# A change to a kernel

A Trainium2 kernel in raw Bass. Each change is traced through the code before it is run; then its result is given, and at the end why.

## The inputs

From the reference program:

~~~python
kernel_name = 'mk_xattn_ffn_d1_seqx_r8_32c9e2'
~~~

The reference program's inputs, by name, type and shape:

~~~text
x: float32 [8, 256, 128]
ctx_1024: float32 [8, 64, 128]
L0_xattn_Wq: float32 [128, 128]
L0_xattn_bq: float32 [128]
L0_xattn_Wk: float32 [128, 128]
L0_xattn_bk: float32 [128]
L0_xattn_Wv: float32 [128, 128]
L0_xattn_bv: float32 [128]
L0_xattn_Wo: float32 [128, 128]
L0_xattn_bo: float32 [128]
L0_ffn_norm1_w: float32 [128]
L0_ffn_norm2_w: float32 [128]
L0_ffn_Wq: float32 [128, 128]
L0_ffn_Wdkv: float32 [64, 128]
L0_ffn_Wuk: float32 [128, 64]
L0_ffn_Wuv: float32 [128, 64]
L0_ffn_Wo: float32 [128, 128]
L0_ffn_ln_g: float32 [64]
L0_ffn_ln_b: float32 [64]
L0_ffn_gate_w: float32 [4, 128]
L0_ffn_gate_b: float32 [4]
L0_ffn_W1: float32 [4, 512, 128]
L0_ffn_b1: float32 [4, 512]
L0_ffn_W2: float32 [4, 128, 512]
L0_ffn_b2: float32 [4, 128]
~~~

## The kernel

This version passes the check below. Parts that the changes do not touch are left out, as marked.

~~~python
from contextlib import ExitStack
import concourse.bass as bass
import numpy as np
from concourse import mybir
F32 = mybir.dt.float32
F16 = mybir.dt.float16
BF16 = mybir.dt.bfloat16
I32 = mybir.dt.int32
ALU = mybir.AluOpType
ACT = mybir.ActivationFunctionType
AX_X = mybir.AxisListType.X
P = 128
B, T, D = 8, 256, 128
S = 64
TT = T // P
NT = B * TT
PAIRS = B // 2
LN_EPS, RMS_EPS = 1e-5, 1e-6
TOPK = 11
WARM = 8
GAIN = 64.0
LOWEST = -3.0e38
WKT, WVT, WQB, WO, BKV, CTX, BO = 0, 128, 256, 385, 513, 515, 1027
PACK1 = BO + D
H, DH, L = 16, 8, 64
SCALE = float(DH) ** -0.5
SROWS = 4 * DH + 1
RING = 4
CHUNK = 2 * (T + P)
UNITS = H // 2
MAXU = 3 * H // 4
WQ, WQR, WDKV, WOF, N1, N2, ROPE = 0, 128, 256, 320, 448, 449, 450
WUK, WUKR, WUV, LNG, LNB = 962, 1090, 1218, 1346, 1347
PACK2 = 1348
E, HID = 4, 512
HK = HID // P
REGION = TT * B + 1
SLOTS = NT + E - 1
RING3 = 4
ROW = 2 * D + 1
NOWHERE = 2 * NT * P
W1, TOKEN, B1, W2 = 0, 2048, 2065, 2081
PACK3 = W2
GATE, N2ROW, GB, RANK, EDGE, SLOT, SLOTP, B2 = 0, 512, 640, 644, 648, 712, 731, 750
PACK4 = B2 + E * D
def build(nc, x, pack1, dft_x, dft_k, inv, pack2, pack3, pack4, sorted_rows, out):
    with ExitStack() as ctx:
        def sb(name, shape, dt=F32):
            return ctx.enter_context(nc.sbuf_tensor(name, shape, dt))
        def sem(name):
            return ctx.enter_context(nc.semaphore(name))
        PS = ctx.enter_context(nc.psum_tensor("PS", [P, 8, 512], F32))
        X = sb("X", [P, NT, D])
        XB = sb("XB", [P, NT, D])
        XN = sb("XN", [P, NT, D])
# ... lines 56 to 78 left out
        def tiles(a, par, g):
            return a[:].rearrange("p (g a c h) d -> p g c a (h d)", a=2, c=2, h=TT)[:, g, par]
# ... lines 81 to 102 left out
        vst = sb("vst", [P, 2, TT, H, P])
# ... lines 104 to 111 left out
        EX = [PS[:, 2 * n:2 * n + 2, :].rearrange("p a b -> p (a b)") for n in range(2)]
        AV = PS[:, 6, :]
        def blocks(a, first):
            return bass.AP(a.tensor, a.offset + first, [list(a.ap[0]), [P * H // 2, 2 * TT], [P + DH, H // 2], [1, DH]])
        MISC = PS[:, 7, :]
        def tile_of(a, b, t=0, n=1):
            return a[:].rearrange("p n d -> p (n d)")[:, bass.ds(b * T + t * P, n * P)]
        ones_ok, ones_in = sem("ones_ok"), sem("ones_in")
        settled = sem("settled")
        w3 = sb("w3", [P, PACK3])
        w4 = sb("w4", [P, PACK4])
        tri = sb("tri", [P, P], BF16)
        onesb = sb("onesb", [P, P], BF16)
        blank = sb("blank", [P, ROW])
        rows = sb("rows", [P, 2, TT, ROW])
        sq = sb("sq", [P, TT, P], BF16)
        ssq = sb("ssq", [P, TT])
        sqe = sb("sqe", [P, TT])
        rr = sb("rr", [P, TT])
        dot = sb("dot", [P, TT, E, D], BF16)
        logit = sb("logit", [P, TT, E])
        lead = sb("lead", [P, TT, 1])
        tied = sb("tied", [P, TT, E])
        hit = sb("hit", [P, TT, E], BF16)
        cum = sb("cum", [P, E], BF16)
        place = sb("place", [P, TT, E])
        pos = sb("pos", [P, 2, TT], I32)
        pad_at = sb("pad_at", [1, E], I32)
        full = sb("full", [1, E, NT])
        count = sb("count", [1, E])
        ends = sb("ends", [1, E])
        beyond = sb("beyond", [1, SLOTS, E])
        skip = sb("skip", [1, SLOTS, E])
        shift = sb("shift", [1, E])
        base = sb("base", [1, SLOTS])
        chosen = sb("chosen", [1, SLOTS])
        slot_row = sb("slot_row", [1, SLOTS], I32)
        slot_b = sb("slot_b", [1, SLOTS], I32)
        slot_h = sb("slot_h", [1, SLOTS], I32)
        w1h = [sb(f"w1h{c}", [P, E * P], F16) for c in range(HK)]
        w1l = [sb(f"w1l{c}", [P, E * P], F16) for c in range(HK)]
        second = [sb(f"second{c}", [P, E * D]) for c in range(HK)]
        yh = sb("yh", [P, 2, P], F16)
        yl = sb("yl", [P, 2, P], F16)
        late, used = vst[:].rearrange("p a t h c -> p (a t h c)"), 0
        def view(*shape):
            nonlocal used
            n = int(np.prod(shape))
            used += n
            names = "abc"[:len(shape)]
            dims = {c: m for c, m in zip(names, shape)}
            return late[:, used - n:used].rearrange(f"p ({' '.join(names)}) -> p {' '.join(names)}", **dims)
        srt = view(RING3, ROW)
        hT3, res, fin = view(2, HK, P), view(2, D), view(2, D)
        where = sb("where", [P, 2], I32)
        w3_in, w3_ok, w4_in, w4_ok, blank_ok = (sem(n) for n in ("w3_in", "w3_ok", "w4_in", "w4_ok", "blank_ok"))
        ssq_ok, sqe_ok, rr_ok, xs_ok, rows_ok, logit_ok, choice, hit_ok, place_pe, place_ok, pos_ok, cum_ok = (
            sem(n) for n in ("ssq_ok", "sqe_ok", "rr_ok", "xs_ok", "rows_ok", "logit_ok", "choice", "hit_ok",
                             "place_pe", "place_ok", "pos_ok", "cum_ok"))
        sent, pad_in = [sem("sent0"), sem("sent1")], sem("pad_in")
        total_pe, table, slots_ok = sem("total_pe"), sem("table"), sem("slots_ok")
        srt_in = [sem(f"srt_in{k}") for k in range(RING3)]
        yT_pe, yh_ok, yl_ok, hid_pe, out_pe, res_ok, where_ok, fin_ok, w1_halves = (sem(n) for n in (
            "yT_pe", "yh_ok", "yl_ok", "hid_pe", "out_pe", "res_ok", "where_ok", "fin_ok", "w1_halves"))
        second_in = sem("second_in")
        relu_ok = [sem("relu_ok0"), sem("relu_ok1")]
        put = [sem("put0"), sem("put1")]
        w2_in, ids, w2_ok = sem("w2_in"), sem("ids"), sem("w2_ok")
        a_stats, a_aggr, a_eps, a_rstd, hs_ok, xn1_ok = (sem(n) for n in (
            "a_stats", "a_aggr", "a_eps", "a_rstd", "hs_ok", "xn1_ok"))
        prep_pe, hT_sb, q_tmp, q_sum, q_hi, q_ok = (sem(n) for n in (
            "prep_pe", "hT_sb", "q_tmp", "q_sum", "q_hi", "q_ok"))
        lat_sb, l_stats, l_aggr, l_eps, l_rstd, latn_ok, latT_sb = (sem(n) for n in (
            "lat_sb", "l_stats", "l_aggr", "l_eps", "l_rstd", "latn_ok", "latT_sb"))
        k_tmp, k_sum, k_hi, k_ok, v_sb = (sem(n) for n in ("k_tmp", "k_sum", "k_hi", "k_ok", "v_sb"))
        stack_in, m_in = sem("stack_in"), [sem("m_in0"), sem("m_in1")]
        max_pe, max_ok, m_pe, m_neg = sem("max_pe"), sem("max_ok"), sem("m_pe"), sem("m_neg")
        sc_pe, exp_ok, mask_ok, av_pe = sem("sc_pe"), sem("exp_ok"), sem("mask_ok"), sem("av_pe")
        rec_ok, attn_ok, fin_pe, x2_ok, vst_ok = (sem(n) for n in (
            "rec_ok", "attn_ok", "fin_pe", "x2_ok", "vst_ok"))
        av_sb, nbias_ok = sem("av_sb"), sem("nbias_ok")
        x_in = [sem(f"x_in{c}") for c in range(4)]
        w1_in, fx_in, fk_in, iv_in = sem("w1_in"), sem("fx_in"), sem("fk_in"), sem("iv_in")
        stats_a, stats_b, var_eps, rstd_ok, xn_ok, xb_ok = (sem(n) for n in (
            "stats_a", "stats_b", "var_eps", "rstd_ok", "xn_ok", "xb_ok"))
        consts, bias_rows = sem("consts"), sem("bias_rows")
        fold_pe, fold_sb, kqv_pe, kqv_sb = sem("fold_pe"), sem("fold_sb"), sem("kqv_pe"), sem("kqv_sb")
        kdft_pe, kdft_sb, xdft_pe, prod_ok, cross_ok = (sem(n) for n in (
            "kdft_pe", "kdft_sb", "xdft_pe", "prod_ok", "cross_ok"))
        mean_pe, topk, mean_exp_in, mean_exp, soft_ok, x1_pe, x1_ok = (sem(n) for n in (
            "mean_pe", "topk", "mean_exp_in", "mean_exp", "soft_ok", "x1_pe", "x1_ok"))
        circ_in = [sem(f"circ_in{b}") for b in range(B)]
        block = ctx.enter_context(nc.Block())
        def table_of(eng, table, first, n, most):
            return nc.values_load_multi_w_load_instructions(
                table[0:1, bass.ds(first, n)], engines=[eng.engine], min_val=0, max_val=most,
                skip_runtime_bounds_check_because="the table's entries are made from counts of tokens")[1]
        def hidden_tile(c):
            return w3[:, W1:W1 + E * HID].rearrange("p (e c k) -> p e c k", e=E, c=HK)[:, :, c]
        def by_expert(a):
            return a[:].rearrange("p (e k) -> p e k", e=E)
        def group(q, ahead):
            return RING3 + ahead if not isinstance(q, int) or q == 0 else SLOTS % RING3
        def later(s, n):
            return not isinstance(s, int) or s + n < SLOTS
        def has(b):
            return not isinstance(b, int) or 0 <= b < B
        def steps(eng, first, last):
            for i in range(first, 2):
                yield i, i % 2
            with eng.Fori(1, 3) as pair:
                yield 2 * pair, 0
                yield 2 * pair + 1, 1
            for i in range(6, last + 1):
                yield i, i % 2
        def slots(eng):
            for k in range(RING3):
                yield 0, k
            with eng.Fori(1, SLOTS // RING3) as q:
                for k in range(RING3):
                    yield q, k
            for k in range(SLOTS % RING3):
                yield SLOTS // RING3, k
        def early(i):
            return isinstance(i, int) and i < 0
        def wait(eng, s, value):
            if not isinstance(value, int) or value > 0:
                eng.wait_ge(s, value)
        def settle(eng, b):
            if not isinstance(b, int):
                eng.sem_inc(settled, 1)
        def stack(sp, b, par):
            wait(sp, sc_pe, UNITS * (b - 1))
            settle(sp, b)
            for n, done, dst in ((0, q_ok, qs), (1, k_ok, ks)):
                sp.wait_ge(done, b + 1)
                settle(sp, b)
                for c in range(4):
                    part = c // 2 if n == 0 else c % 2
                    sp.dma_start(dst[DH * c:DH * c + DH, par, :, :], parts[:, n, part, :]).then_inc(stack_in, 16)
        def m_row(sp, b, par, half):
            sp.wait_ge(m_neg, 2 * b + half + 1)
            settle(sp, b)
            wait(sp, sc_pe, UNITS * (b - 1))
            settle(sp, b)
            sp.dma_start(qs[4 * DH:SROWS, par, 8 * half:8 * half + 8, :], mneg[:, half, :]).then_inc(m_in[half], 16)
        def pad(eng, half):
            eng.wait_ge(slots_ok, 1)
            for at in table_of(eng, pad_at, half * E // 2, E // 2, (REGION * E - 1) * P):
                eng.dma_start(sorted_rows[bass.ds(at, P)], blank[:]).then_inc(pad_in, 16)
        @block.sync
        def _(sp):
# ... lines 264 to 275 left out
            for n in range(E - 1):
                at = (REGION * E + n) * P
                sp.dma_start(sorted_rows[at:at + P], blank[:]).then_inc(pad_in, 16)
            for i, par in steps(sp, -2, 8):
                if has(i + 1):
# ... lines 281 to 290 left out
            for q, k in slots(sp):
                s = RING3 * q + k
                at = sp.value_load(slot_row[0:1, bass.ds(s, 1)], min_val=0, max_val=(REGION * E + E - 2) * P)
                if not isinstance(q, int) or q:
                    sp.wait_ge(yT_pe, s - RING3 + 1)
                    sp.wait_ge(res_ok, s - RING3 + 1)
                    sp.wait_ge(where_ok, s - RING3 + 1)
                sp.dma_start(srt[:, k, :], sorted_rows[bass.ds(at, P)]).then_inc(srt_in[k], 16)
            for n in range(2):
                sp.wait_ge(put[n], 16 * ((SLOTS + 1 - n) // 2))
        def negate(act, b, half):
            act.wait_ge(m_pe, 2 * b + half + 1)
            wait(act, m_in[half], 16 * b)
            act.activation(mneg[:, half, :], MISC[0:H // 2, 0:T], ACT.Copy, scale=-1.0).then_inc(m_neg, 1)
        def high_half(act, b, n, total, high):
            act.wait_ge(total, b + 1)
            wait(act, stack_in, 128 * b)
            act.activation(parts[:, n, 0, :], qk[:], ACT.Copy).then_inc(high, 1)
        def scaled(act, b):
            act.wait_ge(nbias_ok, b + 1)
            wait(act, prep_pe, 6 * b - 5)
            settle(act, b)
            for t in range(TT):
                act.activation(hs[:, t, :], tile_of(X, b, t), ACT.Identity, bias=nbias[:, 1, t:t + 1],
                               scale=ars[:, 1, t:t + 1]).then_inc(hs_ok, 1)
# ... lines 316 to 335 left out
        def _(act):
# ... lines 337 to 341 left out
            for c in range(HK):
                act.dma_start(second[c][:], pack3[:, W2 + E * D * c:W2 + E * D * (c + 1)]).then_inc(second_in, 16)
            act.dma_start(w4[:], bass.AP(pack4.tensor, pack4.offset, [[0, P], [1, PACK4]])).then_inc(w4_in, 16)
            for n in range(4):
                act.wait_ge(kdft_pe, n + 1)
# ... lines 347 to 406 left out
            def high_features(s, par):
                act.wait_ge(yT_pe, s + 1)
                wait(act, hid_pe, 2 * s - 2)
                act.activation(yh[:, par, :], PS[:, 0, 0:P], ACT.Copy).then_inc(yh_ok, 1)
            def relus(s, par, at):
                act.wait_ge(hid_pe, 2 * s + 1)
                wait(act, out_pe, s - 1)
                settle(act, s)
                for c in range(HK // 2):
                    act.activation(hT3[:, par, c], PS[:, 1 + 2 * par, P * c:P * c + P], ACT.Relu,
                                   bias=w3[:, B1:B1 + E * HK][:, bass.ds(at, HK)][:, c:c + 1]).then_inc(relu_ok[0], 1)
            act.wait_ge(slots_ok, 4)
            columns = table_of(act, slot_h, 0, 1, HK * (E - 1))
# ... lines 420 to 430 left out
        def mask(pool, n, u):
            p = probs[:, u % RING, :]
            pool.wait_ge(exp_ok, n + 1)
            settle(pool, n)
            for blocks in (p[:, 0:2 * T].rearrange("p (h q) -> p h q", h=2)[:, :, 0:P],
                           p[:, 2 * T:CHUNK].rearrange("p (h q) -> p h q", h=2)):
                pool.affine_select(out=blocks, in_=blocks, compare_op=ALU.is_ge, fill=0.0, base=0,
                                   pattern=[[0, 2], [1, P]], channel_multiplier=-1).then_inc(mask_ok, 1)
        @block.gpsimd
        def _(pool):
# ... lines 441 to 456 left out
            for c in range(4):
                pool.wait_ge(stats_b, 4 * (c + 1))
                pool.tensor_scalar(rstd[:, 4 * c:4 * c + 4, 0:1], mv[:, 4 * c:4 * c + 4, 1:2], 1e-5, None,
                                   ALU.add).then_inc(var_eps, 1)
                pool.wait_ge(var_eps, c + 1)
                pool.tensor_tensor(rstd[:, 4 * c:4 * c + 4, 1:2], rstd[:, 4 * c:4 * c + 4, 0:1],
                                   half[:, 0:4].rearrange("p (a b) -> p a b", b=1), ALU.pow).then_inc(rstd_ok, 1)
            pool.wait_ge(w1_in, 16)
            for c in range(4):
                pool.wait_ge(x_in[c], 16)
                for t in range(4 * c, 4 * c + 4):
                    pool.tensor_tensor(XB[:, t, :], X[:, t, :], w1[:, BO:BO + D], ALU.add).then_inc(xb_ok, 1)
            pool.memset(tri[:], 1.0).then_inc(w4_ok, 1)
            pool.memset(onesb[:], 1.0).then_inc(w4_ok, 1)
# ... lines 471 to 477 left out
            pool.wait_ge(w3_in, 16)
            pool.tensor_copy(blank[:, 2 * D:ROW], w3[:, TOKEN + NT:TOKEN + NT + 1]).then_inc(blank_ok, 1)
            pool.tensor_scalar(w3[:, W1:W1 + E * HID], w3[:, W1:W1 + E * HID], w2[:, N2:N2 + 1], GAIN,
                               ALU.mult, ALU.mult).then_inc(w3_ok, 1)
            pool.tensor_scalar(w3[:, B1:B1 + E * HK], w3[:, B1:B1 + E * HK], GAIN, None, ALU.mult).then_inc(w3_ok, 1)
            pool.wait_ge(w4_in, 16)
            gate = w4[:, GATE:GATE + E * D].rearrange("p (e d) -> p e d", e=E)
            pool.tensor_tensor(gate, gate, w4[:, N2ROW:N2ROW + D].rearrange("p (e d) -> p e d", e=1).broadcast_to(
                [P, E, D]), ALU.mult).then_inc(w4_ok, 1)
            for c in range(HK):
                pool.wait_ge(w1_halves, HK + c)
                pool.tensor_tensor(by_expert(w1l[c]), hidden_tile(c), by_expert(w1h[c]), ALU.subtract).then_inc(
                    w1_halves, 1)
            for i, par in steps(pool, -2, 9):
                for u in range(UNITS):
                    if has(i):
                        mask(pool, UNITS * i + u, u)
                    if (u == 0 and has(i + 2) and not (early(i) and has(i + 1))) or (u == 3 and early(i) and not has(i + 1)):
                        b = i + 2 if u == 0 else i + 3
                        pool.wait_ge(a_aggr, TT * (b + 1))
                        wait(pool, hs_ok, TT * b)
                        wait(pool, xn1_ok, TT * b)
                        settle(pool, b)
                        pool.tensor_scalar(aeps[:, 0, :], amv[:, :, 1], LN_EPS, None, ALU.add).then_inc(a_eps, 1)
                        pool.tensor_scalar(aeps[:, 1, :], amv[:, :, 1], 1.0 + RMS_EPS, LN_EPS * RMS_EPS,
                                           ALU.mult, ALU.add).then_inc(a_eps, 1)
                        pool.wait_ge(a_eps, 2 * b + 2)
                        pool.tensor_tensor(ars[:], aeps[:], half[:, 0:2 * TT].rearrange("p (a b) -> p a b", b=TT),
                                           ALU.pow).then_inc(a_rstd, 1)
                    if u == 4 and has(i + 2):
                        b = i + 2
                        pool.wait_ge(l_aggr, TT * (b + 1))
                        wait(pool, latn_ok, TT * b)
                        settle(pool, b)
                        pool.tensor_scalar(leps[:], lmv[:, :, 1], LN_EPS, None, ALU.add).then_inc(l_eps, 1)
                        pool.wait_ge(l_eps, b + 1)
                        pool.tensor_tensor(lrs[:], leps[:], half[:, 0:TT], ALU.pow).then_inc(l_rstd, 1)
                    if u == (7 if has(i) else 0) and has(i - 1):
                        b = i - 1
                        pool.wait_ge(ssq_ok, TT * b + TT)
                        wait(pool, rr_ok, b)
                        settle(pool, b)
                        pool.tensor_scalar(sqe[:], ssq[:], 1.0 / D, RMS_EPS, ALU.mult, ALU.add).then_inc(sqe_ok, 1)
                        pool.wait_ge(sqe_ok, b + 1)
                        wait(pool, rows_ok, TT * b)
                        settle(pool, b)
                        pool.tensor_tensor(rr[:], sqe[:], half[:, 0:TT], ALU.pow).then_inc(rr_ok, 1)
                    if u == (7 if has(i) else 0) and has(i - 1):
                        b, n = i - 1, 1 - par
                        pool.wait_ge(x2_ok, b + 1)
                        wait(pool, sent[n], 16 * (b - n))
                        settle(pool, b)
                        for t in range(TT):
                            pool.tensor_tensor(rows[:, n, t, D:2 * D], tile_of(X, b, t), tile_of(XN, b, t),
                                               ALU.add).then_inc(xs_ok, 1)
                        pool.tensor_copy(rows[:, n, :, 2 * D], w3[:, bass.ds(TT * b + TOKEN, TT)]).then_inc(xs_ok, 1)
                    if u == (6 if has(i) else 4) and has(i - 2):
                        b = i - 2
                        pool.wait_ge(pos_ok, b + 1)
                        pool.wait_ge(xs_ok, (TT + 1) * (b + 1))
                        settle(pool, b)
                        for t in range(TT):
                            pool.indirect_dma_start(sorted_rows, bass.IndirectOffsetOnAxis(ap=pos[:, par, t:t + 1], axis=0),
                                                    rows[:, par, t, :], None).then_inc(sent[par], 16)
            pool.wait_ge(slots_ok, 4)
            def residual(q, k):
                s, par = RING3 * q + k, k % 2
                at = pool.value_load(slot_b[0:1, bass.ds(s, 1)], min_val=0, max_val=D * (E - 1))
                pool.wait_ge(srt_in[k], 16 * (q + 1))
                wait(pool, fin_ok, s - 1)
                settle(pool, s)
                pool.tensor_tensor(res[:, par, :], srt[:, k, D:2 * D], w4[:, B2:B2 + E * D][:, bass.ds(at, D)],
                                   ALU.add).then_inc(res_ok, 1)
            residual(0, 0)
            for q, k in slots(pool):
                s, par = RING3 * q + k, k % 2
                if not isinstance(s, int) or s + 1 < SLOTS:
                    residual(q + (k + 1) // RING3, (k + 1) % RING3)
                pool.wait_ge(fin_ok, s + 1)
                settle(pool, s)
                pool.indirect_dma_start(out.rearrange("b t d -> (b t) d"),
                                        bass.IndirectOffsetOnAxis(ap=where[:, par:par + 1], axis=0), fin[:, par, :],
                                        None, bounds_check=NT * P - 1, oob_is_err=False).then_inc(put[par], 16)
        def scores(pe, b, par, u):
            n = UNITS * b + u
            if u == 0:
                pe.wait_ge(m_in[0], 16 * (b + 1))
            if u == 4:
                pe.wait_ge(m_in[1], 16 * (b + 1))
            wait(pe, exp_ok, n - 1)
            for j in range(2):
                pe.matmul(EX[u % 2][:, T * j:T * j + T], ks[:, par, 2 * u + j, 0:P],
                          qs[:, par, 2 * u + j, :], start=True, stop=True)
            for j in range(2):
                ins = pe.matmul(EX[u % 2][:, 2 * T + P * j:2 * T + P * j + P], ks[:, par, 2 * u + j, P:T],
                                qs[:, par, 2 * u + j, P:T], start=True, stop=True)
            ins.then_inc(sc_pe, 1)
        def weigh(pe, b, par, u):
            n = UNITS * b + u
            pe.wait_ge(mask_ok, 2 * n + 2)
            if u == 0:
                wait(pe, av_sb, b)
                pe.wait_ge(v_sb, b + 1)
            for j in range(2):
                h = 2 * u + j
                out = AV[:, T * (h // 8):T * (h // 8) + T]
                pe.matmul(out, vst[:, par, 0, h, :], probs[:, u % RING, T * j:T * j + T], start=(h % 8 == 0),
                          stop=False, skip_group_check=True)
                ins = pe.matmul(out[:, P:T], vst[:, par, 1, h, :], probs[:, u % RING, 2 * T + P * j:2 * T + P * j + P],
                                start=False, stop=(h % 8 == 7), skip_group_check=True)
            ins.then_inc(av_pe, 1)
        def maxima(pe, b, par, v):
            n = MAXU * b + v
            if v == 0:
                pe.wait_ge(stack_in, 128 * (b + 1))
            wait(pe, max_ok, n - 1)
            bank = PS[:, 4 + v % 2, :]
            g, r = v // 3, v % 3
            rows = 4 * DH
            if r < 2:
                for j in range(2):
                    h = 4 * g + 2 * r + j
                    pe.matmul(bank[:, T * j:T * j + T], qs[0:rows, par, h, P:T], ks[0:rows, par, h, :],
                              start=(j == 0), stop=False, skip_group_check=True)
                ins = pe.matmul(bank.rearrange("p (h k) -> p h k", h=2)[:, :, P:T], identb[:], causal[:, 0:2, :],
                                start=False, stop=True, skip_group_check=True)
            else:
                for j in range(4):
                    h = 4 * g + j
# ... lines 607 to 611 left out
        def turn_maxima(pe, b, par, half):
# ... lines 613 to 617 left out
            elif has(b + 1):
                pe.wait_ge(k_tmp, b + 2)
            else:
                pe.wait_ge(m_neg, 2 * b + 1)
            for t in range(TT):
                ins = pe.transpose(MISC[0:H // 2, P * t:P * t + P], mx[:, par, t, 8 * half:8 * half + 8], ident[:])
            ins.then_inc(m_pe, 1)
        def finish(pe, b):
# ... lines 626 to 630 left out
            elif has(b + 1):
                pe.wait_ge(m_neg, 2 * b + 4)
            else:
                pe.wait_ge(place_ok, b - 1)
            for t in range(TT):
# ... lines 636 to 653 left out
        def values(pe, b):
            pe.wait_ge(k_tmp, b + 1)
            wait(pe, m_neg, 2 * b)
            for t in range(TT):
                ins = pe.matmul(MISC[:, P * t:P * t + P], latT[:, P * t:P * t + P], w2[0:L, WUV:WUV + P],
                                start=True, stop=True)
            ins.then_inc(prep_pe, 1)
# ... lines 661 to 696 left out
        def _(pe):
# ... lines 698 to 784 left out
            def turn_rows(q, k):
                s = RING3 * q + k
                pe.wait_ge(srt_in[k], 16 * (q + 1))
                wait(pe, yl_ok, s)
                pe.transpose(PS[:, 0, 0:P], srt[:, k, 0:D], ident[:]).then_inc(yT_pe, 1)
            def hidden(s, par, c, at):
                o = PS[:, 1 + 2 * par + c // 2, P * (c % 2):P * (c % 2) + P]
                high, low = w1h[c][:, bass.ds(at, P)], w1l[c][:, bass.ds(at, P)]
                pe.matmul(o, high, yh[:, par, :], start=True, stop=False)
                pe.matmul(o, high, yl[:, par, :], start=False, stop=False)
                ins = pe.matmul(o, low, yh[:, par, :], start=False, stop=True)
                if c % 2:
                    ins.then_inc(hid_pe, 1)
            pe.wait_ge(slots_ok, 4)
            pe.wait_ge(w1_halves, 2 * HK)
            pe.wait_ge(second_in, 16 * HK)
            weights = table_of(pe, slot_b, 0, 2, D * (E - 1))
            for s in range(3):
# ... lines 803 to 807 left out
            for q, k in slots(pe):
# ... lines 809 to 812 left out
                pe.wait_ge(relu_ok[1], 2 * s + 2)
                wait(pe, fin_ok, s - 1)
                if later(s, 2):
                    pe.wait_ge(yl_ok, s + 3)
# ... lines 817 to 825 left out
        def norm(dve, c):
            dve.wait_ge(rstd_ok, c + 1)
            for t in range(4 * c, 4 * c + 4):
                dve.tensor_scalar(XN[:, t, :], X[:, t, :], mv[:, t, 0:1], rstd[:, t, 1:2],
                                  ALU.subtract, ALU.mult).then_inc(xn_ok, 1)
        def rotate(dve, b, filled, tmp, total):
            dve.wait_ge(prep_pe, filled)
            dve.tensor_tensor(rope[:], MISC, w2[:, ROPE:ROPE + 512], ALU.mult).then_inc(tmp, 1)
            dve.wait_ge(tmp, b + 1)
            dve.tensor_tensor(qk[:], rope[:, 0:T], rope[:, T:2 * T], ALU.add).then_inc(total, 1)
            dve.wait_ge(total, b + 1)
        def low_half(dve, b, n, high, done):
            wait(dve, stack_in, 128 * b)
            dve.wait_ge(high, b + 1)
            dve.tensor_tensor(parts[:, n, 1, :], qk[:], parts[:, n, 0, :], ALU.subtract).then_inc(done, 1)
        def prep_dve(dve, b, u):
# ... lines 842 to 848 left out
            if u == 1:
# ... lines 850 to 852 left out
                dve.scalar_tensor_tensor(out=nbias[:], in0=amv[:, :, 0:1].rearrange("p t a -> p a t").broadcast_to(
                    [P, 2, TT]), scalar=-1.0, in1=ars[:], op0=ALU.mult, op1=ALU.mult).then_inc(nbias_ok, 1)
            if u == 4:
                dve.wait_ge(lat_sb, b + 1)
# ... lines 857 to 864 left out
            if u == 5:
                dve.wait_ge(l_rstd, b + 1)
                for t in range(TT):
                    dve.tensor_scalar(latn[:, t, :], lat[:, t, :], lmv[:, t, 0:1], lrs[:, t:t + 1],
                                      ALU.subtract, ALU.mult).then_inc(latn_ok, 1)
            if u == 7:
                rotate(dve, b, 6 * b + 5, k_tmp, k_sum)
        def normalize(dve, b, parts_of):
            for c in parts_of:
                dve.wait_ge(av_sb, b + 1)
                dve.reciprocal(rec[:, P * c:P * c + P], avs[P // 2:P, P * c:P * c + P]).then_inc(rec_ok, 1)
            for c in parts_of:
                dve.wait_ge(rec_ok, 4 * b + c + 1)
                wait(dve, fin_pe, b)
                n, at = c // 2, P * (c % 2)
                dve.tensor_tensor(attnT[64 * n:64 * n + 64, at:at + P], avs[0:P // 2, P * c:P * c + P],
                                  rec[:, P * c:P * c + P], ALU.mult).then_inc(attn_ok, 1)
        def row_max(dve, b, par, v):
            dve.wait_ge(max_pe, MAXU * b + v + 1)
            bank = PS[:, 4 + v % 2, :]
            g, r = v // 3, v % 3
            if r < 2:
                dve.tensor_reduce(mx[:, par, 1, 4 * g + 2 * r:4 * g + 2 * r + 2],
                                  bank.rearrange("p (h k) -> p h k", h=2), AX_X, ALU.max).then_inc(max_ok, 1)
            else:
                dve.tensor_reduce(mx[:, par, 0, 4 * g:4 * g + 4],
                                  bank.rearrange("p (h k) -> p h k", h=4), AX_X, ALU.max).then_inc(max_ok, 1)
        def score(dve, b, par):
            dve.wait_ge(rows_ok, TT * b + TT)
            for t in range(TT):
                for e in range(E):
                    dve.scalar_tensor_tensor(out=dot[:, t, e], in0=rows[:, par, t, 0:D], scalar=1.0,
                                             in1=w4[:, GATE + D * e:GATE + D * e + D], op0=ALU.mult, op1=ALU.mult,
                                             accum_out=logit[:, t, e:e + 1]).then_inc(logit_ok, 1)
        def choose(dve, b):
            row = lambda at: w4[:, at:at + E].rearrange("p (t e) -> p t e", t=1).broadcast_to([P, TT, E])
            dve.wait_ge(logit_ok, TT * E * (b + 1))
            dve.tensor_tensor(logit[:], logit[:], row(GB), ALU.add).then_inc(choice, 1)
            dve.wait_ge(choice, 5 * b + 1)
            dve.tensor_reduce(lead[:], logit[:], AX_X, ALU.max).then_inc(choice, 1)
            dve.wait_ge(choice, 5 * b + 2)
            dve.tensor_tensor(tied[:], logit[:], lead[:].broadcast_to([P, TT, E]), ALU.is_equal).then_inc(choice, 1)
            dve.wait_ge(choice, 5 * b + 3)
            dve.tensor_tensor(tied[:], tied[:], row(RANK), ALU.mult).then_inc(choice, 1)
            dve.wait_ge(choice, 5 * b + 4)
            dve.tensor_reduce(lead[:], tied[:], AX_X, ALU.max).then_inc(choice, 1)
# ... lines 911 to 913 left out
        def rank(dve, b, par):
            dve.wait_ge(place_pe, b + 1)
            dve.tensor_tensor(place[:], MISC[:, 0:TT * E].rearrange("p (t e) -> p t e", t=TT), hit[:],
                              ALU.mult).then_inc(place_ok, 1)
            dve.wait_ge(hit_ok, b + 1)
            for t in range(TT):
                wait(dve, cum_ok, TT * b + t)
                dve.tensor_tensor(cum[:], cum[:], hit[:, t, :], ALU.add).then_inc(cum_ok, 1)
            dve.wait_ge(place_ok, b + 1)
            with nc.allow_low_precision(reason="row numbers are whole"):
                dve.tensor_reduce(pos[:, par, :].rearrange("p (t e) -> p t e", e=1), place[:], AX_X,
                                  ALU.add).then_inc(pos_ok, 1)
        @block.vector
        def _(dve):
            for c in range(4):
# ... lines 929 to 941 left out
                if c == 1:
# ... lines 943 to 946 left out
                    for n in range(PAIRS):
                        dve.wait_ge(kqv_pe, n + 1)
                        dve.tensor_tensor(kqv[:, n, :], PS[:, n, 0:257], biasbc[:], ALU.add).then_inc(kqv_sb, 1)
                if c > 1:
                    norm(dve, c - 1)
# ... lines 952 to 957 left out
            for n in range(4):
                dve.wait_ge(xdft_pe, n + 1)
                dve.wait_ge(kdft_sb, n + 1)
                dve.tensor_tensor(prod[:, n, :], PS[:, n, :], kd[:, n, :], ALU.mult).then_inc(prod_ok, 1)
                dve.wait_ge(prod_ok, n + 1)
                dve.tensor_reduce(cross[:, n % 2, :, n // 2:n // 2 + 1], prod[:, n, :].rearrange("p (a b) -> p a b", b=P),
                                  AX_X, ALU.add).then_inc(cross_ok, 1)
            dve.wait_ge(w2_in, 16)
            dve.tensor_scalar(w2[:, WQ:WDKV + L], w2[:, WQ:WDKV + L], w2[:, N1:N1 + 1], None,
                              ALU.mult).then_inc(w2_ok, 1)
            dve.wait_ge(ids, 3)
            dve.tensor_copy(identb[:], ident[:]).then_inc(w2_ok, 1)
# ... lines 970 to 974 left out
            dve.wait_ge(topk, 3)
            dve.tensor_scalar(tot[:, 0:1], top[:, 0:1], -1.0, None, ALU.mult).then_inc(topk, 1)
            dve.match_replace(work[:, 0, :], top[:, 0:8], mean[:], LOWEST).then_inc(topk, 1)
            dve.wait_ge(topk, 5)
# ... lines 979 to 985 left out
            dve.scalar_tensor_tensor(out=work[:, 0, :], in0=work[:, 0, :], scalar=0.99 * LOWEST, in1=work[:, 1, :],
                                     op0=ALU.is_le, op1=ALU.mult, accum_out=tot[:, 1:2]).then_inc(topk, 1)
            dve.wait_ge(topk, 9)
            dve.reciprocal(tot[:, 2:3], tot[:, 1:2]).then_inc(topk, 1)
            dve.wait_ge(topk, 10)
            dve.tensor_scalar(soft[:].rearrange("p (a b) -> p a b", a=2), work[:, 0:1, :].broadcast_to([B, 2, T]),
                              tot[:, 2:3], None, ALU.mult).then_inc(soft_ok, 1)
            dve.wait_ge(xb_ok, NT)
            for n in range(4):
                par, g = n % 2, n // 2
                dve.wait_ge(x1_pe, 4 * g + 3 + par)
                dve.tensor_tensor(tiles(X, par, g), PS[:, 2 * par + g, :].rearrange("p (a d) -> p a d", d=T),
                                  tiles(XB, par, g), ALU.add).then_inc(x1_ok, 1)
                if n == 0:
                    dve.wait_ge(x1_ok, 1)
# ... lines 1001 to 1005 left out
            for i, par in steps(dve, -2, 9):
                for u in range(UNITS):
                    if u == (5 if has(i) else 1) and has(i - 1):
                        b = i - 1
                        dve.wait_ge(fin_pe, b + 1)
                        dve.wait_ge(xn1_ok, TT * (b + 1))
                        dve.tensor_tensor(tile_of(XN, b, 0, TT), MISC[:, 0:T], tile_of(XN, b, 0, TT),
                                          ALU.add).then_inc(x2_ok, 1)
                    if has(i + 2) and u == 0 and not early(i):
                        prep_dve(dve, i + 2, 0)
                    if has(i - 1) and not has(i) and u == 0:
                        normalize(dve, i - 1, range(4))
                    if u == 0 and has(i - 2):
                        score(dve, i - 2, par)
                    if u == (0 if has(i) else 2) and has(i - 2):
                        choose(dve, i - 2)
                    if has(i + 2) and u == 1 and not early(i):
                        prep_dve(dve, i + 2, 1)
                    if u == 3 and has(i + 3) and not has(i + 1):
                        prep_dve(dve, i + 3, 0)
                    if has(i - 1) and has(i) and 1 <= u <= 4:
                        normalize(dve, i - 1, [u - 1])
                    if has(i + 2) and u >= 2:
                        prep_dve(dve, i + 2, u)
                    if u == 6 and has(i + 3) and not has(i + 1):
                        prep_dve(dve, i + 3, 1)
                    if u == (5 if has(i) else 3) and has(i - 2):
                        rank(dve, i - 2, par)
                    if u == 7 and has(i + 2) and not has(i):
                        low_half(dve, i + 2, 1, k_hi, k_ok)
                    if u >= 2 and has(i + 1):
# ... lines 1037 to 1043 left out
            flat_of = lambda a: a.rearrange("p (e n) -> p e n", n=1)
            edges = w4[0:1, EDGE:EDGE + E * NT].rearrange("p (e n) -> p e n", e=E)
            dve.tensor_tensor(full[:], flat_of(MISC[0:1, 0:E]).broadcast_to([1, E, NT]), edges,
                              ALU.is_gt).then_inc(table, 1)
            dve.tensor_copy(pad_at[:], MISC[0:1, 0:E]).then_inc(slots_ok, 1)
            dve.wait_ge(table, 1)
            dve.tensor_reduce(flat_of(count[:]), full[:], AX_X, ALU.add).then_inc(table, 1)
            dve.wait_ge(table, 2)
            dve.tensor_scalar(shift[:], count[:], -1.0, float(REGION), ALU.mult, ALU.add).then_inc(table, 1)
            dve.tensor_copy(ends[:, 0:1], count[:, 0:1]).then_inc(table, 1)
            for e in range(1, E):
                dve.wait_ge(table, 3 + e)
                dve.tensor_tensor(ends[:, e:e + 1], ends[:, e - 1:e], count[:, e:e + 1], ALU.add).then_inc(table, 1)
            dve.wait_ge(table, 3 + E)
            slot = w4[0:1, SLOT:SLOT + SLOTS]
            across = lambda a: a.rearrange("p (n e) -> p n e", n=1).broadcast_to([1, SLOTS, E])
            dve.tensor_tensor(beyond[:], slot.rearrange("p (n e) -> p n e", e=1).broadcast_to([1, SLOTS, E]),
                              across(ends[:]), ALU.is_ge).then_inc(table, 1)
            dve.wait_ge(table, 4 + E)
            dve.tensor_tensor(skip[:], beyond[:], across(shift[:]), ALU.mult).then_inc(table, 1)
            dve.tensor_reduce(chosen[:].rearrange("p (n e) -> p n e", e=1), beyond[:, :, 0:E - 1], AX_X,
                              ALU.add).then_inc(table, 1)
            dve.wait_ge(table, 5 + E)
            dve.tensor_reduce(base[:].rearrange("p (n e) -> p n e", e=1), skip[:], AX_X, ALU.add).then_inc(table, 1)
            dve.wait_ge(table, 6 + E)
            dve.tensor_scalar(slot_b[:], chosen[:], float(D), None, ALU.mult).then_inc(slots_ok, 1)
            dve.tensor_scalar(slot_h[:], chosen[:], float(HK), None, ALU.mult).then_inc(slots_ok, 1)
            dve.wait_ge(table, 7 + E)
            dve.scalar_tensor_tensor(out=slot_row[:], in0=base[:], scalar=float(P), in1=w4[0:1, SLOTP:SLOTP + SLOTS],
                                     op0=ALU.mult, op1=ALU.add).then_inc(slots_ok, 1)
            def low_features(s, par):
                dve.wait_ge(yh_ok, s + 1)
                wait(dve, hid_pe, 2 * s - 2)
                dve.tensor_tensor(yl[:, par, :], PS[:, 0, 0:P], yh[:, par, :], ALU.subtract).then_inc(yl_ok, 1)
            def relus(s, par, at):
                dve.wait_ge(hid_pe, 2 * s + 2)
                wait(dve, out_pe, s - 1)
                for c in range(HK // 2, HK):
                    dve.tensor_scalar(hT3[:, par, c], PS[:, 2 + 2 * par, P * (c % 2):P * (c % 2) + P],
                                      w3[:, B1:B1 + E * HK][:, bass.ds(at, HK)][:, c:c + 1], 0.0, ALU.add,
                                      ALU.max).then_inc(relu_ok[1], 1)
            dve.wait_ge(slots_ok, 4)
            columns = table_of(dve, slot_h, 0, 1, HK * (E - 1))
            for s in range(3):
                low_features(s, s % 2)
            relus(0, 0, columns[0])
            for q, k in slots(dve):
                s, par = RING3 * q + k, k % 2
                if k == 0:
                    columns = table_of(dve, slot_h, RING3 * q, group(q, 1), HK * (E - 1))
                if later(s, 1):
                    relus(s + 1, 1 - par, columns[k + 1])
                if later(s, 3):
                    low_features(s + 3, 1 - par)
                dve.wait_ge(srt_in[k], 16 * (q + 1))
                wait(dve, put[par], 32 * q + 16 * (k // 2))
                dve.tensor_copy(where[:, par:par + 1], srt[:, k, 2 * D:ROW]).then_inc(where_ok, 1)
                dve.wait_ge(out_pe, s + 1)
                dve.wait_ge(res_ok, s + 1)
                dve.scalar_tensor_tensor(out=fin[:, par, :], in0=PS[:, 5 + par, 0:D], scalar=1.0 / GAIN,
                                         in1=res[:, par, :], op0=ALU.mult, op1=ALU.add).then_inc(fin_ok, 1)
def fourier():
    t, f = np.arange(T), np.arange(T // 2)
    w = 2 * np.pi / T
    forth = np.concatenate([np.cos(w * np.outer(t, f)), np.cos(np.pi * t)[:, None],
                            -np.sin(w * np.outer(t, f[1:]))], 1)
    delay = (-t) % T
    back = np.concatenate([2 * np.cos(w * np.outer(f, delay)), np.cos(np.pi * delay)[None],
                           2 * np.sin(w * np.outer(f[1:], delay))], 0)
    back[0] = 1
    back /= T * D
    tiles = lambda a: np.ascontiguousarray(a.reshape(TT, P, T).transpose(1, 0, 2).astype(np.float32))
    short = forth[S - 1::-1]
    return tiles(forth), np.concatenate([short, short]).astype(np.float32), tiles(back)
def rotation():
    half = DH // 2
    freq = (1.0 / 10000.0 ** (np.arange(half, dtype=np.float32) / np.float32(half))).astype(np.float32)
    ang = (np.arange(T, dtype=np.float32)[:, None] * freq[None]).astype(np.float32)
    cos, sin = np.cos(ang), np.sin(ang)
    return (np.repeat(np.concatenate([cos, cos], 1).T, H, 0), np.repeat(np.concatenate([-sin, sin], 1).T, H, 0))
def kernel(**inputs):
    import concourse.bacc as bacc
    from concourse.bass_utils import run_bass_kernel_spmd
    a = {k: np.asarray(v) for k, v in inputs.items()}
    xa = lambda n: a["L0_xattn_" + n]
    ff = lambda n: a["L0_ffn_" + n]
    ctx_t = a["ctx_1024"][:, ::-1, :].reshape(PAIRS, 2 * S, D).transpose(2, 0, 1).reshape(D, PAIRS * 2 * S)
    pack1 = np.concatenate([xa("Wk").T, xa("Wv").T, xa("Wq").T, xa("bq")[:, None], xa("Wo"), xa("bk")[:, None],
                            xa("bv")[:, None], ctx_t, np.broadcast_to(xa("bo"), (P, D))], 1)
    rows = np.arange(D).reshape(H, DH)
    by_feature, partner = rows.T.reshape(D), np.roll(rows, DH // 2, axis=1).T.reshape(D)
    low = np.concatenate([ff("Wuk")[by_feature].T, ff("Wuk")[partner].T, ff("Wuv").T, ff("ln_g")[:, None],
                          ff("ln_b")[:, None]], 1)
    low = np.concatenate([low, low])
    pack2 = np.concatenate([ff("Wq")[by_feature].T, ff("Wq")[partner].T, ff("Wdkv").T, ff("Wo").T,
                            ff("norm1_w")[:, None], ff("norm2_w")[:, None], *rotation(), low], 1)
    w1 = ff("W1").transpose(2, 0, 1).reshape(D, E * HID)
    w2 = ff("W2").transpose(2, 0, 1).reshape(HK, P, E, D).transpose(1, 0, 2, 3).reshape(P, HK * E * D)
    tokens = (P * np.arange(NT)[None] + np.arange(P)[:, None]).astype(np.float32)
    b1 = ff("b1").reshape(E * HK, P).T
    pack3 = np.concatenate([w1, tokens, NOWHERE + np.arange(P, dtype=np.float32)[:, None], b1, w2], 1)
    edges = P * (REGION * np.arange(E)[:, None] + np.arange(NT)[None])
    constants = [E - np.arange(E), edges.ravel(), np.arange(SLOTS), P * np.arange(SLOTS)]
    pack4 = np.concatenate([ff("gate_w").ravel(), ff("norm2_w"), ff("gate_b"),
                            *(c.astype(np.float32) for c in constants), ff("b2").ravel()])[None]
# ... lines 1149 to 1153 left out
    aps = {k: nc.dram_tensor(k, v.shape, mybir.dt.from_np(v.dtype), kind="ExternalInput").ap()
           for k, v in arrays.items()}
    out = nc.dram_tensor("out", (B, T, D), F32, kind="ExternalOutput").ap()
    sorted_rows = nc.dram_tensor("sorted_rows", ((REGION * E + E - 1) * P, ROW), F32, kind="Internal").ap()
    build(nc, sorted_rows=sorted_rows, out=out, **aps)
    res = run_bass_kernel_spmd(nc, [arrays], core_ids=[0])
    return res.results[0]["out"]
~~~

## The check

Each version is built for the chip and then run in the instruction-level simulator with its race detector on. The run must end, and the outputs must be finite and agree with the reference within bounds. A version can fail by a data race, a semaphore race, a deadlock, NaN or inf, wrong values, a read of memory that it has not written, or a refusal by the build. The simulator fills memory that was never written with NaN and refuses most reads of bytes that still belong to an earlier tile.

## Change 1, to the kernel above

~~~diff
--- before.py
+++ after.py
@@ -162,8 +162,8 @@
             dims = {c: m for c, m in zip(names, shape)}
             return late[:, used - n:used].rearrange(f"p ({' '.join(names)}) -> p {' '.join(names)}", **dims)
         srt = view(RING3, ROW)
-        hT3, res, fin = view(2, HK, P), view(2, D), view(2, D)
-        where = sb("where", [P, 2], I32)
+        hT3, res, fin = view(2, HK, P), view(RING3, D), view(RING3, D)
+        where = sb("where", [P, RING3], I32)
         w3_in, w3_ok, w4_in, w4_ok, blank_ok = (sem(n) for n in ("w3_in", "w3_ok", "w4_in", "w4_ok", "blank_ok"))
         ssq_ok, sqe_ok, rr_ok, xs_ok, rows_ok, logit_ok, choice, hit_ok, place_pe, place_ok, pos_ok, cum_ok = (
             sem(n) for n in ("ssq_ok", "sqe_ok", "rr_ok", "xs_ok", "rows_ok", "logit_ok", "choice", "hit_ok",
@@ -541,22 +541,23 @@
                                                     rows[:, par, t, :], None).then_inc(sent[par], 16)
             pool.wait_ge(slots_ok, 4)
             def residual(q, k):
-                s, par = RING3 * q + k, k % 2
+                s = RING3 * q + k
                 at = pool.value_load(slot_b[0:1, bass.ds(s, 1)], min_val=0, max_val=D * (E - 1))
                 pool.wait_ge(srt_in[k], 16 * (q + 1))
-                wait(pool, fin_ok, s - 1)
+                wait(pool, fin_ok, s - RING3 + 1)
                 settle(pool, s)
-                pool.tensor_tensor(res[:, par, :], srt[:, k, D:2 * D], w4[:, B2:B2 + E * D][:, bass.ds(at, D)],
+                pool.tensor_tensor(res[:, k, :], srt[:, k, D:2 * D], w4[:, B2:B2 + E * D][:, bass.ds(at, D)],
                                    ALU.add).then_inc(res_ok, 1)
             residual(0, 0)
+            residual(0, 1)
             for q, k in slots(pool):
                 s, par = RING3 * q + k, k % 2
-                if not isinstance(s, int) or s + 1 < SLOTS:
-                    residual(q + (k + 1) // RING3, (k + 1) % RING3)
+                if later(s, 2):
+                    residual(q + (k + 2) // RING3, (k + 2) % RING3)
                 pool.wait_ge(fin_ok, s + 1)
                 settle(pool, s)
                 pool.indirect_dma_start(out.rearrange("b t d -> (b t) d"),
-                                        bass.IndirectOffsetOnAxis(ap=where[:, par:par + 1], axis=0), fin[:, par, :],
+                                        bass.IndirectOffsetOnAxis(ap=where[:, k:k + 1], axis=0), fin[:, k, :],
                                         None, bounds_check=NT * P - 1, oob_is_err=False).then_inc(put[par], 16)
         def scores(pe, b, par, u):
             n = UNITS * b + u
@@ -1084,8 +1085,14 @@
                                       ALU.max).then_inc(relu_ok[1], 1)
             dve.wait_ge(slots_ok, 4)
             columns = table_of(dve, slot_h, 0, 1, HK * (E - 1))
+            def numbers(q, k):
+                dve.wait_ge(srt_in[k], 16 * (q + 1))
+                wait(dve, put[k % 2], 32 * q - 16 + 16 * (k // 2) if not isinstance(q, int) or q else 0)
+                dve.tensor_copy(where[:, k:k + 1], srt[:, k, 2 * D:ROW]).then_inc(where_ok, 1)
             for s in range(3):
                 low_features(s, s % 2)
+            numbers(0, 0)
+            numbers(0, 1)
             relus(0, 0, columns[0])
             for q, k in slots(dve):
                 s, par = RING3 * q + k, k % 2
@@ -1095,13 +1102,12 @@
                     relus(s + 1, 1 - par, columns[k + 1])
                 if later(s, 3):
                     low_features(s + 3, 1 - par)
-                dve.wait_ge(srt_in[k], 16 * (q + 1))
-                wait(dve, put[par], 32 * q + 16 * (k // 2))
-                dve.tensor_copy(where[:, par:par + 1], srt[:, k, 2 * D:ROW]).then_inc(where_ok, 1)
+                if later(s, 2):
+                    numbers(q + (k + 2) // RING3, (k + 2) % RING3)
                 dve.wait_ge(out_pe, s + 1)
                 dve.wait_ge(res_ok, s + 1)
-                dve.scalar_tensor_tensor(out=fin[:, par, :], in0=PS[:, 5 + par, 0:D], scalar=1.0 / GAIN,
-                                         in1=res[:, par, :], op0=ALU.mult, op1=ALU.add).then_inc(fin_ok, 1)
+                dve.scalar_tensor_tensor(out=fin[:, k, :], in0=PS[:, 5 + par, 0:D], scalar=1.0 / GAIN,
+                                         in1=res[:, k, :], op0=ALU.mult, op1=ALU.add).then_inc(fin_ok, 1)
 def fourier():
     t, f = np.arange(T), np.arange(T // 2)
     w = 2 * np.pi / T
~~~

### Trace

1. Hunks in order.
 - Views: `res` and `fin` grow from 2 to 4 columns of D inside `late`, which aliases `vst`. `where` grows from [P, 2] to [P, 4] I32.
 - Pool: `residual` writes `res[:, k]` and waits `fin_ok` for `s - RING3 + 1`. Two residuals now precede the loop, and the loop runs residual two slots ahead. The scatter reads `where[:, k:k+1]` and `fin[:, k]`, still on `put[par]`.
 - DVE, new function: `numbers(q, k)` holds the `where` copy, with a new `put` value. It is called for slots 0 and 1 before the loop.
 - DVE, loop: the old srt_in/put/copy block goes and `numbers` for s+2 replaces it. The fin instruction writes `fin[:, k]` and reads `res[:, k]`.

2. Space and aliasing. `vst` per partition is 2\*2\*16\*128 = 8192 floats.
 - The views are srt 4\*257 = 1028, hT3 2\*4\*128 = 1024, res 512 and fin 512, a total of 3076. No overrun.
 - Do the new bytes reach the half of `vst` used by the last batch? Half 0 is elements 0..4095 and b = 7 uses half 1, so all views stay in half 0, as the old 2564 did.
 - Half 0 is last read by `weigh` at b = 6. Pool and DVE write the views only after `slots_ok` reaches 4. DVE makes those increments after the batch loop, which contains `normalize` and its `av_sb` waits for b = 7. PE's b = 6 products come earlier in that chain. Closed.
 - `where` grows 8 bytes, so no sum is needed.

3. Which slots run? SLOTS = 19. `slots` gives q = 0 (s 0..3), Fori q = 1..3 (s 4..15), and a tail q = 4 with k = 0..2 (s 16..18).
 - Pool residuals: 0 and 1 before the loop. q = 0 then does (0,2), (0,3), (1,0), (1,1), which are s = 2..5. Fori q = 1 does s = 6..9, and q = 3 does 14..17.
 - In the tail, s = 16 has `later(16, 2)`: 18 < 19, giving 18. For s = 17, 19 < 19 is false. Total 19, each once and in order.
 - `numbers` follows the same list on DVE. Inside the Fori s is not an int, so `later` is true, and 15+2 = 17 is a valid slot.

4. Is `res[:, k]` overwritten while fin still reads it? Residual of slot s waits `fin_ok >= s - 3`, so fins 0..s-4 are done, and slot s-4 is the previous user of column k. Slot 4 waits 1, slot 9 waits 6 (fin 5), and slot 18 waits 15 (fin 14). Slots 0..3 skip the wait and have new columns. DVE reads after `res_ok >= s+1`, counted on one engine in slot order. Closed.

5. Is `where[:, k]` overwritten while the scatter of s-4 still reads it? The wait is `put[k % 2]` at `32*q - 16 + 16*(k//2)`.
 - Slot 4 (q1,k0): put[0] >= 16, scatter 0.
 - Slot 5: put[1] >= 16, scatter 1.
 - Slot 6 (q1,k2): 32, scatters 0 and 2.
 - Slot 11 (q2,k3): 64, scatters 1, 3, 5, 7.
 - Slot 18 (q4,k2): 128-16+16 = 128, eight scatters 0..14.
 - Each value names exactly the scatters through s-4. For q = 0 the conditional covers the whole expression and gives 0, and these columns are fresh.

6. Can different DMAs meet that wait? The Trainium skill's page on DMA warns that two in-flight DMAs sharing a semaphore can fill a count early. The ring of four suggests scatters s-2 and s could both fly on `put[par]`.
 - Scatter s is issued after `fin_ok >= s+1`. On DVE, fin(s) follows `numbers(s+2)`, which waits for scatter s-2 in full.
 - At s = 2, numbers(4) waits put[0] = 16 before fin(2), so scatter 2 cannot contribute. At s = 9, numbers(11) waits put[1] = 64 before fin(9). At s = 16, numbers(18) waits 128 before fin(16).
 - At s = 17 and 18 there is no `numbers`, so scatters 15 and 17, and 16 and 18, may fly together. The only later waits are SP's `16 * ((SLOTS + 1 - n) // 2)`: 160 for put[0] (ten scatters) and 144 for put[1] (nine). These are full totals, which no partial mix can reach. Closed.

7. Is `fin[:, k]` rewritten under a scatter? fin(s) replaces the data of scatter s-4. `numbers(s)`, two trips earlier on DVE, already waited for that scatter. For the tail, fin(17) relies on numbers(17) at trip 15: q = 4, k = 1 gives put[1] >= 112, seven scatters 1..13. fin(18) relies on 128, through scatter 14. Both cover the column, and the missing tail calls lose nothing.

8. Does the scatter see its row numbers? For slot s the copy to `where[:, k]` stands on DVE two trips before fin(s), and slots 0 and 1 are copied before the loop. The scatter waits `fin_ok >= s+1`. VectorE is strict FIFO, as the Trainium skill's PSUM page describes. Semaphores cover it too for most slots: the copy's `where_ok` is further ahead of fin than a single instruction, with relus and an earlier fin between. The next write to column k is numbers(s+4) at trip s+2, gated on this scatter. Closed.

9. fin(s) reads PSUM and `res`, not `srt`, so for its reads it needs only `out_pe` and `res_ok`, both kept. `numbers` carries its own `srt_in[k] >= 16*(q+1)`. The next load of `srt[:, k]` waits `where_ok >= s-3`, `res_ok` and `yT_pe`, so a column is not reloaded before its copy, residual and transpose, and the srt_in count cannot be met early.

10. Is there a cycle? At DVE trip s, numbers(s+2) needs load s+2, which needs `where_ok`, `res_ok` and `yT_pe` for slot s-2. Copy s-2 ran at trip s-4 and residual s-2 at Pool trip s-4.
 - It also needs scatter s-2, issued after fin(s-2), already done. Before that scatter Pool does residual(s), needing fin(s-4) and load s, which needs only slot s-4 work.
 - `low_features(s+3)` needs load s+3, hence copy s-1 (trip s-3) and residual s-1 (Pool trip s-3). Pool then needs fin(s-5) for it.
 - First trips: numbers(0,0) and (0,1) need loads 0 and 1, which have no ring waits. Last trips: residual(18) waits fin_ok 15 at Pool trip 16, already met. Some printed PE and ACT parts are left out, but DVE issues nothing they need later than before, except copies that moved earlier behind loads already prefetched. No cycle.

11. Operands: `tensor_copy` fp32 to I32 on one SBUF column, Pool's add wholly in SBUF, and an int32 [P, 1] offset column. `k` is a Python int everywhere, so column indices are static. Dynamic `32*q - 16` is at least 16 for q >= 1, and `s - RING3 + 1` has the form SP uses. `numbers` is defined before use, and `par` remains defined for PS and `put`. Register use rises slightly in the expressions; nothing printed shows a limit reached.

12. Weighing. No fault was found. The riskiest new access is the DVE write of `where[:, k:k+1]` and later `fin[:, k]` under an outstanding scatter on a shared `put` semaphore. It is closed by `wait(dve, put[k % 2], 32*q - 16 + 16*(k//2) ...)` standing before the fin that releases the next scatter of that parity. The forecast is a pass.

Verdict before the run: it passes the check (chance of passing: 88 in 100).

### Result

The version passed the check.

## Why change 1 passed

A near version failed with a data race:

~~~text
RaceCondition: Single-core race (core 0)
WRITE(vst) without proper synchronization with prior op READ(vst) that updates put1 to 128, but this WRITE only waited on put1 >= 112. The prior op is SDMA packets on SWDGE queue 0 (qPoolDynamic) engines 0,1,2,3,4,5,6,7,8,9,10,11,12,13,14,15 (#31 on engine 0).
Prior Instruction I-2184 :  PL DMACopy out=[dt.float32@out_set:[[128, 2048], [1, 128]]] in=[dt.float32@vst_set+2692:[[8192, 128], [1, 128]], dt.int32@where_set+3:[[4, 128], [1, 1]], R[Pool_val_2047_2182]] queue=qPoolDynamic mode=Copy oob_is_err=False cce_op=AluOpType.bypass single_packet=False ant_dge_precooked=False  update:S[put1]+=16
[cut]
~~~

From that version to this one:

~~~diff
--- before.py
+++ after.py
@@ -163,5 +163,5 @@
             return late[:, used - n:used].rearrange(f"p ({' '.join(names)}) -> p {' '.join(names)}", **dims)
         srt = view(RING3, ROW)
-        hT3, res, fin = view(2, HK, P), view(RING3, D), view(2, D)
+        hT3, res, fin = view(2, HK, P), view(RING3, D), view(RING3, D)
         where = sb("where", [P, RING3], I32)
         w3_in, w3_ok, w4_in, w4_ok, blank_ok = (sem(n) for n in ("w3_in", "w3_ok", "w4_in", "w4_ok", "blank_ok"))
@@ -558,5 +558,5 @@
                 settle(pool, s)
                 pool.indirect_dma_start(out.rearrange("b t d -> (b t) d"),
-                                        bass.IndirectOffsetOnAxis(ap=where[:, k:k + 1], axis=0), fin[:, par, :],
+                                        bass.IndirectOffsetOnAxis(ap=where[:, k:k + 1], axis=0), fin[:, k, :],
                                         None, bounds_check=NT * P - 1, oob_is_err=False).then_inc(put[par], 16)
         def scores(pe, b, par, u):
@@ -1107,5 +1107,5 @@
                 dve.wait_ge(out_pe, s + 1)
                 dve.wait_ge(res_ok, s + 1)
-                dve.scalar_tensor_tensor(out=fin[:, par, :], in0=PS[:, 5 + par, 0:D], scalar=1.0 / GAIN,
+                dve.scalar_tensor_tensor(out=fin[:, k, :], in0=PS[:, 5 + par, 0:D], scalar=1.0 / GAIN,
                                          in1=res[:, k, :], op0=ALU.mult, op1=ALU.add).then_inc(fin_ok, 1)
 def fourier():
~~~

The tightest place is the last trips of the DVE loop. `fin(s)` carries no `put` wait of its own. Its protection is the wait inside `numbers`, which runs two slots ahead and stops once `later(s, 2)` is false. At slot 17 the latest put1 wait is the one of `numbers(4, 1)`: 32*4 - 16 + 0 = 112, that is seven scatters, slots 1 to 13.

With `fin[:, k, :]` and four columns, slot 17 writes column 1, last read by the scatter of slot 13, so 112 is enough. Slot 18 writes column 2, last read by slot 14, and `numbers(4, 2)` waited for 128.

The near version has two `fin` columns indexed by `par`. Slot 17 then overwrites column 1 while the scatter of slot 15 may still be reading it, and that scatter brings put1 to 128. The message fits: `where_set+3` is k = 3, and `vst_set+2692` is 1028 + 1024 + 512 + 128, column 1 of `fin`. The WRITE is likely the DVE instruction of slot 17. In the starting kernel `wait(dve, put[par], 32 * q + 16 * (k // 2))` gave 128 in slot 17's own trip.

The rule, from the message and from the DMA page: a compute write over a DMA's source needs to be ordered after that DMA has finished reading it, as a wait for that DMA's full semaphore count does.

On a chip. No chip run of this version is shown, and a pass in the simulator leaves that open.

The trace in hindsight. The forecast was right. Step 7 decided it: it took the tail, where `numbers` no longer runs, and found put1 >= 112 enough for slot 13 and 128 enough for slot 14. Steps 5 and 6 recount correctly.

Step 8 is false in "Semaphores cover it too for most slots". Pool's scatter waits only for `fin_ok`, and the only printed `where_ok` wait is SP's. The load of slot s+3 waits `where_ok` >= s, which omits copy s. What orders the copy before the scatter is DVE's in-order queue, with the copy issued well before the fin whose completion Pool awaits.

Step 10 rested partly on left-out PE and ACT lines; the completed run settles its deadlock doubt in the simulator.

To carry over. When a buffer's reuse is guarded by a wait belonging to another buffer that is prefetched some slots ahead, check the final slots, where the prefetch stops, and confirm that the last wait issued covers the previous reader of each column still to be written.
